# A change to a kernel

A Trainium2 kernel in raw Bass. Each change is traced through the code before it is run; then its result is given, and at the end why.

## The inputs

The reference program's inputs, by name, type and shape:

~~~text
x: float32 [4, 96, 56, 56]
L0_conv_w_qkv: float32 [144, 96]
L0_conv_w_proj: float32 [96, 48]
L0_conv_b_proj: float32 [96]
L1_conv_w_in: float32 [384, 96]
L1_conv_conv_w: float32 [192, 1, 3, 3]
L1_conv_conv_b: float32 [192]
L1_conv_x_proj_weight: float32 [8, 38, 192]
L1_conv_dt_projs_weight: float32 [8, 192, 6]
L1_conv_dt_projs_bias: float32 [8, 192]
L1_conv_A_logs: float32 [1536, 16]
L1_conv_Ds: float32 [1536]
L1_conv_ln_w: float32 [192]
L1_conv_ln_b: float32 [192]
L1_conv_w_out: float32 [96, 192]
L2_conv_w1: float32 [192, 96]
L2_conv_b1: float32 [192]
L2_conv_w2: float32 [96, 192]
L2_conv_b2: float32 [96]
L2_conv_ln_w: float32 [96]
L2_conv_ln_b: float32 [96]
L3_conv_in_proj_w: float32 [384, 96]
L3_conv_conv_w: float32 [192, 1, 3, 3]
L3_conv_conv_b: float32 [192]
L3_conv_x_proj_w: float32 [4, 38, 192]
L3_conv_dt_proj_w: float32 [4, 192, 6]
L3_conv_dt_proj_b: float32 [4, 192]
L3_conv_A_log: float32 [4, 192, 16]
L3_conv_Ds: float32 [4, 192]
L3_conv_ln_g: float32 [192]
L3_conv_ln_b: float32 [192]
L3_conv_c1_w: float32 [384, 192, 1, 1]
L3_conv_c1_b: float32 [384]
L3_conv_bn1_g: float32 [384]
L3_conv_bn1_b: float32 [384]
L3_conv_bn1_m: float32 [384]
L3_conv_bn1_v: float32 [384]
L3_conv_c2_w: float32 [384, 1, 3, 3]
L3_conv_c2_b: float32 [384]
L3_conv_bn2_g: float32 [384]
L3_conv_bn2_b: float32 [384]
L3_conv_bn2_m: float32 [384]
L3_conv_bn2_v: float32 [384]
L3_conv_c3_w: float32 [96, 384, 1, 1]
L3_conv_c3_b: float32 [96]
L3_conv_se1_w: float32 [48, 96]
L3_conv_se1_b: float32 [48]
L3_conv_se2_w: float32 [96, 48]
L3_conv_se2_b: float32 [96]
~~~

## The kernel

This version passes the check below. Parts that the changes do not touch are left out, as marked.

~~~python
from contextlib import ExitStack
import numpy as np
import concourse.bass as bass
from concourse import mybir
F32 = mybir.dt.float32
BF16 = mybir.dt.bfloat16
ALU = mybir.AluOpType
ACT = mybir.ActivationFunctionType
AX = mybir.AxisListType
H = W = 56
L = H * W
T = 448
NT = L // T
# ... lines 14 to 17 left out
        self.nc, self.D, self.names = nc, D, 0
        self.PS = ctx.enter_context(nc.psum_tensor("PS", [128, 8, 512], F32))
    def sb(self, ctx, name, shape, dt=F32):
        self.names += 1
        return ctx.enter_context(self.nc.sbuf_tensor(f"{name}_{self.names}", shape, dt))
# ... lines 23 to 55 left out
def rows8(ap):
    return ap.rearrange("p (a b) -> p a b", b=56)
def prologue(chip, ctx, D):
    K = {}
# ... lines 60 to 64 left out
        K[name] = chip.sb(ctx, name, shape, dt)
# ... lines 66 to 82 left out
            e.tensor_scalar(K["nident"][:], K["ident"][:], -1.0, None, ALU.mult)
# ... lines 84 to 104 left out
def bank7_uses():
    n = {}
    def use(*key):
        n[key] = len(n)
# ... lines 109 to 119 left out
    last = None
    for g in range(NG):
        b, h = divmod(g, 3)
        for at in range(NS):
            if last is not None:
                use("comb", *last)
                last = None
            m = g * NS + at - 3
            if m >= 0 and m % 13 == 12:
                last = divmod(m // 13, NT)
# ... lines 130 to 142 left out
def attention(chip, K, D, src, dst, scr):
    PS = chip.PS
    scale = float(C) ** -0.5
    B7 = bank7_uses()
    with ExitStack() as ctx:
        sb = lambda n, s, d=F32: chip.sb(ctx, n, s, d)
# ... lines 149 to 151 left out
        xres, xg = sb("xres", [C, 2, L]), sb("xg", [C, L])
# ... lines 153 to 183 left out
        def pe(e):
# ... lines 185 to 219 left out
            def rows(g, i):
# ... lines 221 to 223 left out
                tiles = range(4 * i, min(4 * i + 4, 25))
# ... lines 225 to 258 left out
            last = None
            for g in range(NG):
# ... lines 261 to 265 left out
                for at in range(NS):
# ... lines 267 to 278 left out
                    if last is not None:
                        combine(*last)
                        last = None
# ... lines 282 to 285 left out
                    elif m >= 0 and m % 13 == 12:
                        pv(m)
                        last = divmod(m // 13, NT)
# ... lines 289 to 304 left out
        def act(e):
            def prep(b, f):
                if f == 3:
# ... lines 308 to 311 left out
                    e.activation(parts[0][:], xg[:], ACT.Square, accum_out=v_).then_inc(gn_act, 1)
                elif f == 4:
                    e.wait_ge(b7_full, B7["norm", b, 4] + 1)
                    e.activation(r_, pm, ACT.Sqrt, bias=K["eps5"][0:C, :]).then_inc(b7_free, 1)
                elif 8 <= f < 8 + 2 * NT:
                    t = (f - 8) // 2
                    cols = slice(t * T, t * T + T)
                    if f % 2 == 0:
                        e.wait_ge(b7_full, B7["qk", b, t] + 1)
                        e.activation(parts[0][:, cols], PS[0:C, 7, 0:T], ACT.Copy).then_inc(qk_hi, 1)
                    else:
                        e.wait_ge(b7_free, B7["qk", b, t] + 1)
                        e.activation(parts[1][:, cols], rem[:, t % 2, :], ACT.Copy).then_inc(qk_mid, 1)
                elif f >= 8 + 2 * NT:
# ... lines 326 to 332 left out
                    e.activation(V[0:kn, b % 2, t, :, 0:16], PS[0:kn, 7, 0:48].rearrange("p (h d) -> p h d", h=3),
                                 ACT.Copy).then_inc(b7_free, 1)
            def rows(g, i):
# ... lines 336 to 338 left out
                e.activation(Q[g % NQ][96:99, q0:q0 + n], PS[0:3, 7, 0:n], ACT.Copy).then_inc(b7_free, 1)
            def out(m):
# ... lines 341 to 345 left out
                e.activation(ev[:, qc % 2, :], PS[:, 4, 0:T], ACT.Copy).then_inc(o_out, 1)
            def combine(g, qc):
# ... lines 348 to 350 left out
                e.activation(ost[:, g % 2, qc * T:qc * T + T], PS[0:32, 7, 0:T], ACT.Copy).then_inc(b7_free, 1)
# ... lines 352 to 355 left out
            last = None
            for g in range(NG):
                b, h = divmod(g, 3)
                for at in range(NS):
# ... lines 360 to 367 left out
                    if last is not None:
                        combine(*last)
                        last = None
                    if n >= 3 and (n - 3) % 13 == 12:
                        out(n - 3)
                        last = divmod((n - 3) // 13, NT)
# ... lines 374 to 381 left out
        def dve(e):
            def prep(b, f):
                x = xg[:]
                if f == 0:
                    e.wait_ge(xg_ld, 16 * (b + 1))
                    e.reduce_sum(s_, x, axis=AX.X).then_inc(gn_dve, 1)
# ... lines 388 to 396 left out
                elif f == 6:
                    e.wait_ge(gn_dve, 4 * b + 3)
                    e.tensor_scalar(x, x, s_, None, ALU.mult).then_inc(gn_dve, 1)
# ... lines 400 to 410 left out
            def maximum(g, u):
# ... lines 412 to 414 left out
                e.tensor_reduce(mx[0:qn, t, i:i + 1], PS[0:qn, 5 + n % 2, 0:T], AX.X, ALU.max).then_inc(mx_red, 1)
            def negative(g):
                steps = 5 * g
                e.wait_ge(mx_red, 175 * (g + 1))
                e.tensor_reduce(mr[:], mx[:], AX.X, ALU.max).then_inc(summed, 1)
                e.wait_ge(summed, steps + 1)
                e.tensor_scalar(mr[:], mr[:], -1.0, None, ALU.mult).then_inc(summed, 1)
# ... lines 422 to 431 left out
            def finish(g, what, qc):
# ... lines 433 to 437 left out
                elif what == "scale":
# ... lines 439 to 442 left out
                    e.tensor_tensor(oh[:, qc % 2, :], ost[0:16, g % 2, cols], rb[:, cols], ALU.mult).then_inc(scaled, 1)
# ... lines 444 to 486 left out
        def sp(e):
            def load_g(b):
                if b:
                    e.wait_ge(b7_full, B7["v", b - 1, 24] + 1)
                e.dma_start(xg[:], src[b]).then_inc(xg_ld, 16)
            def load(b):
                if b >= 2:
                    e.wait_ge(x_out[b % 2], 16 * NT * (b // 2))
                e.dma_start(xres[:, b % 2, :], src[b]).then_inc(x_ld[b % 2], 16)
# ... lines 496 to 533 left out
            for g in range(NG):
# ... lines 535 to 537 left out
                if h == 1 and b + 1 < NI:
                    load(b + 1)
# ... lines 540 to 557 left out
def pieces(order, j, w):
# ... lines 559 to 563 left out
    step, n1 = (w + 1, 56 - j8) if order == 2 else (w - 1, j8 + 1)
    wrap = -56 if order == 2 else 56
    out = [(j8, [[1, 8], [step, n1]], 0, [[56, 8], [1, n1]])]
    if n1 < 56:
        out.append((j8 + wrap + n1 * step, [[1, 8], [step, 56 - n1]], n1, [[56, 8], [1, 56 - n1]]))
# ... lines 569 to 571 left out
def mirrored(off, dims, ro, rd):
    back = lambda o, ds: o + sum((k - 1) * s for s, k in ds)
    return back(off, dims), [[-s, k] for s, k in dims], T - 1 - back(ro, rd), rd
class Layer:
    def __init__(self, pre, ratio, scans, width, dup):
        self.pre, self.ratio, self.scans, self.width, self.dup = pre, ratio, scans, width, dup
L1 = Layer("l1", False, [(0, False), (1, False), (0, True), (1, True), (2, False), (3, False), (2, True), (3, True)], 64, 8)
L3 = Layer("l3", True, [(0, False), (0, True), (1, False), (1, True)], 56, 0)
def edges(e, pad, done):
    e.memset(view(pad, 0, [[58 * 58, 3], [57 * 58, 2], [1, 58]]), 0.0)
    e.memset(view(pad, 58, [[58 * 58, 3], [58, 56], [57, 2]]), 0.0).then_inc(done, 1)
def taps(e, acc, pad, cw, c, t, done, group):
    o = rows8(acc)
    for k in range(9):
        dy, dx = k // 3, k % 3
        x = pad[:, c, 8 * t + dy:8 * t + dy + 8, dx:dx + 56]
        if k == 0:
            e.tensor_scalar(o, x, cw[:, c, 0:1], None, ALU.mult).then_inc(done, 1)
        else:
            e.wait_ge(done, 9 * group + k)
            e.scalar_tensor_tensor(out=o, in0=x, scalar=cw[:, c, k:k + 1], in1=o, op0=ALU.mult,
                                   op1=ALU.add).then_inc(done, 1)
class SplitTaps:
    RING = 4
    def __init__(self, sb, sems, pad, cw):
        self.tmp = sb("tmp", [128, self.RING, T])
        self.pad, self.cw = pad, cw
        self.made, self.used = sems("made"), sems("used")
    def act(self, e, c, t, g, j):
# ... lines 601 to 604 left out
        x = self.pad[:, c, 8 * t + j // 3:8 * t + j // 3 + 8, j % 3:j % 3 + 56]
        e.activation(rows8(self.tmp[:, n % self.RING, :]), x, ACT.Copy,
                     scale=self.cw[:, c, j:j + 1]).then_inc(self.made, 1)
    def pool(self, e, g, acc):
        for j in range(1, 9):
            n = 9 * g + j
            e.wait_ge(self.made, n + 1)
            if j > 1:
                e.wait_ge(self.used, 8 * g + j - 1)
            e.tensor_tensor(acc, self.tmp[:, (n - 1) % self.RING, :] if j == 1 else acc, self.tmp[:, n % self.RING, :],
# ... lines 615 to 625 stand in the diff
        cw, cb = sb("cw", [128, 3, 9]), sb("cb", [128, 3])
        diag = sb("diag", [128, 9, 128])
# ... lines 628 to 634 stand in the diff
        w_ld = sems("w_ld")
        x_ld = [sems("x_ld") for _ in range(2)]
        gn_sum, gn_mm, gn_mean, gn_act, gn_done = (sems(s) for s in ("gn_sum", "gn_mm", "gn_mean", "gn_act", "gn_done"))
        pad_zero, diag_ready = sems("pad_zero"), sems("diag_ready")
        full, drained = sems("full"), sems("drained")
        tapped, ready = sems("tapped"), sems("ready")
        split = SplitTaps(sb, sems, pad, cw)
        z_out = [sems("z_out") for _ in range(3)]
        def image(c, t):
            return view(xc, c * H * w + 8 * t * w, [[w, 8], [1, 56]])
        def rows_in(c, t):
            return NT * c + min(t + 1, NT - 1) + 1
        def pe(e):
            for i in range(2):
                s, m, v, r = (small[:, i, j:j + 1] for j in range(4))
                e.wait_ge(gn_sum, i + 1)
                e.matmul(PS[0:C, 4 + i, 0:1], K["gn"][:], s, start=True, stop=True).then_inc(gn_mm, 1)
                e.wait_ge(gn_act, 2 * i + 1)
# ... lines 653 to 678 stand in the diff
                                 ACT.Copy).then_inc(drained, 1)
                else:
                    if t:
                        e.wait_ge(z_out[c - 3], 16 * t)
                    e.activation(zst[:, c - 3, :], PS[:, n % 4, 0:T],
                                 ACT.Copy if lay.ratio else ACT.Silu).then_inc(drained, 1)
            def finish(who, g):
# ... lines 686 to 700 stand in the diff
                e.activation(junk[:], xg[i][:], ACT.Square, bias=m, scale=-1.0, accum_out=v).then_inc(gn_act, 1)
                e.wait_ge(gn_mm, 2 * i + 2)
                e.activation(r, PS[0:C, 6 + i, 0:1], ACT.Sqrt, bias=K["eps5"][0:C, :]).then_inc(gn_act, 1)
            e.wait_ge(w_ld, 48)
            for n in range(3):
                drain(n)
            at, where = 3, finishes(groups)
            for m in range(9 * len(groups["G"])):
                g, j = divmod(m, 9)
                c, t = groups["G"][g]
# ... lines 711 to 713 left out
                if j == 0:
                    e.wait_ge(drained, rows_in(c, t))
                split.act(e, c, t, g, j)
                if at < len(tiles):
                    drain(at)
# ... lines 719 to 725 stand in the diff
                s, m, v, r = (small[:, i, j:j + 1] for j in range(4))
                e.wait_ge(x_ld[i], 16)
                e.reduce_sum(s, xg[i][:], axis=AX.X).then_inc(gn_sum, 1)
                e.wait_ge(gn_mm, 2 * i + 1)
# ... lines 730 to 733 left out
                e.wait_ge(gn_mean, i + 1)
                e.tensor_scalar(xg[i][:], xg[i][:], m, s, ALU.subtract, ALU.mult).then_inc(gn_done, 1)
            e.wait_ge(w_ld, 48)
            for g, (c, t) in enumerate(groups["D"]):
# ... lines 738 to 744 stand in the diff
            for k in range(9):
                a = e.tensor_scalar(diag[:, k, :], K["ident"][:], cw[:, 2, k:k + 1], None, ALU.mult)
            a.then_inc(diag_ready, 1)
            for g in range(len(groups["G"])):
                if g >= 2:
                    e.wait_ge(ready, finished_after(groups, "G", g - 2))
# ... lines 751 to 757 stand in the diff
            for i in range(2):
# ... lines 759 to 766 stand in the diff
                e.wait_ge(z_out[c], 16 * NT)
        chip.stage(pe, act, dve, pool, sp)
# ... lines 769 to 788 stand in the diff
    ON_DVE = 1 if ratio else 2
    NBS = 5 if ratio else 6
    HB, YB, XB = (3, 4, 7) if ratio else (2, 4, 7)
    NA, NW = (4, 3) if ratio else (2, 0)
    NQS = NK * NT
# ... lines 794 to 800 stand in the diff
        k, j = divmod(q, NT)
        order, rev = lay.scans[k]
        return k, j, order, rev, (NT - 1 - j if rev else j)
    with ExitStack() as ctx:
        sb = lambda n, s, d=F32: chip.sb(ctx, n, s, d)
        xp = sb("xp", [128, 2, 3, 76])
        dw = sb("dw", [12, 2, 3, 128])
        A = sb("A", [128, NK, 3, 16])
        db = sb("db", [128, NK, 3])
        ds = sb("ds", [128, 3, NK])
        dsum = sb("dsum", [128, 3])
        xs, dl, du = sb("xs", [128, 3, T]), sb("dl", [128, 2, 3, T]), sb("du", [128, 2, 3, T])
        w1 = sb("w1", [128, 3, T])
        if ratio:
            cs = sb("cs", [128, 2, 3, T])
            one = K["one"][:, 0:1].broadcast_to([128, T])
# ... lines 817 to 820 left out
        dts, rows = sb("dts", [12, T]), sb("rows", [64, T])
# ... lines 822 to 827 left out
        c_ld, set_up, a_exp, y_init = sems("c_ld"), sems("set_up"), sems("a_exp"), sems("y_init")
        xp_ld = [sems("xp_ld") for _ in range(2)]
        x_full, x_free, xs_ready = sems("x_full"), sems("x_free"), sems("xs_ready")
# ... lines 831 to 833 left out
        du_ready, cs_ready = sems("du_ready"), sems("cs_ready")
        total_read = cs_ready if ratio else du_ready
# ... lines 836 to 838 left out
        def decay_at(u):
            return Ar[:, u % NA, :] if ratio else PS[:, u % NA, 0:T]
        def state_at(g, c):
            return PS[:, HB + c, 0:T] if c < ON_DVE else Hr[:, g % NH, c - ON_DVE, :]
        def logs(q):
            return cs[:, q % 2] if ratio else lg
        def pe(e):
            def proj(q):
# ... lines 847 to 849 left out
                if q:
                    e.wait_ge(x_free, use(q, "proj"))
                    e.wait_ge(total_read, 3 * q)
                for c in range(3):
# ... lines 854 to 872 stand in the diff
                elif 3 <= r < 6:
                    pre_delta(q, r - 3)
                elif r == 11:
                    total(q, 1)
            def prepare_late(q, r):
                if r == 9:
                    total(q, 0)
                elif r == 12:
                    total(q, 2)
            def gather_n(g):
                q, nn = divmod(g, 16)
                for c in range(3):
# ... lines 885 to 890 left out
                    e.matmul(PS[:, YB + c, 0:T], K["ident"][:], Hc[:, g % NHC, c, :], start=False,
                             stop=(nn == 15)).then_inc(y_done, 1)
            def seed(q, c):
# ... lines 894 to 898 left out
                for i, p in enumerate(pieces(order, jj, w)):
                    off, dims, ro, rd = mirrored(*p) if rev else p
                    e.matmul(view(PS[:, YB + c, :], ro, rd), K["ident"][:], view(yacc, c * n + off, dims),
# ... lines 902 to 914 left out
        def act(e):
            def gather(q, c):
                k, j, order, rev, jj = tile(q)
                if q:
                    e.wait_ge(x_full, use(q - 1, "proj") + 1)
                    e.wait_ge(du_ready, 3 * q)
                for off, dims, ro, rd in pieces(order, jj, w):
                    ro, rd = run_dims(ro, rd, rev)
                    a = e.activation(view(xs, c * T + ro, rd), view(xc, c * n + off, dims), ACT.Copy)
                a.then_inc(xs_ready, 1)
            def keep_rows(q):
                if q:
                    e.wait_ge(rows_out, 32 * q)
                e.activation(rows[:], PS[0:64, XB, 0:T], ACT.Copy).then_inc(x_free, 1)
            def keep_dts(q):
                if q:
                    e.wait_ge(x_full, use(q - 1, "delta", 2) + 1)
                e.wait_ge(x_full, use(q, "proj") + 1)
                e.activation(dts[:], PS[64:76, XB, 0:T], ACT.Copy)
            def absolute(q, c):
                s, k = q % 2, q // NT
# ... lines 936 to 945 stand in the diff
                e.activation(d, d, ACT.Exp, scale=-1.0).then_inc(expd, 1)
            def one_plus(q, c):
                e.wait_ge(expd, 3 * q + c + 1)
                if q:
                    e.wait_ge(x_full, use(q - 1, "total", c) + 1)
                e.activation(w1[:, c, :], du[:, q % 2, c, :], ACT.Identity, bias=K["one"][:]).then_inc(onep, 1)
            def minus_w(q, c):
                e.wait_ge(onep, 3 * q + c + 1)
                e.activation(w1[:, c, :], w1[:, c, :], ACT.Identity, scale=-1.0, bias=K["one"][:]).then_inc(minus, 1)
            def loga(q, c):
                e.wait_ge(expd, 3 * q + c + 1)
                if ratio and q:
                    e.wait_ge(cs_ready, 3 * q)
# ... lines 959 to 965 stand in the diff
                elif s == 7:
                    keep_dts(q)
                elif s == 8:
                    keep_rows(q)
# ... lines 970 to 975 left out
                elif not ratio and 19 <= s < 22:
                    one_plus(q, s - 19)
                elif not ratio and 22 <= s < 25:
                    minus_w(q, s - 22)
                elif not ratio and 25 <= s < 28:
                    loga(q, s - 25)
                elif s in (31, 35, 40):
                    delta(q, (31, 35, 40).index(s))
            def merge(q, c):
                k, j, order, rev, jj = tile(q)
                e.wait_ge(y_done, 48 * q + 45 + c + 1)
                for off, dims, ro, rd in pieces(order, jj, w):
                    ro, rd = run_dims(ro, rd, rev)
                    a = e.activation(view(yacc, c * n + off, dims), view(PS[:, YB + c, :], ro, rd), ACT.Copy)
                a.then_inc(y_free, 1)
            def decay(u):
                g, c = divmod(u, 3)
                q, nn = divmod(g, 16)
                e.wait_ge(x_free, use(q, "total", 2) + 1)
                if u >= NA:
                    e.wait_ge(s_done, u - NA + 1)
                e.activation(decay_at(u), dl[:, q % 2, c, :], ACT.Exp, scale=A[:, q // NT, c, nn:nn + 1]).then_inc(a_done, 1)
            def weight(u):
# ... lines 999 to 1003 left out
                e.activation(PS[:, u % NW, 0:T], cs[:, q % 2, c, :], ACT.Tanh, scale=A2[:, q // NT, c, nn:nn + 1],
                             bias=K["lneps"][:]).then_inc(w_done, 1)
            def keep_psum(g):
                nn = g % 16
                e.wait_ge(h_done, ON_DVE * (g + 1))
                e.activation(st[:, nn, 0:ON_DVE], PS[:, HB:HB + ON_DVE, T - 1], ACT.Copy).then_inc(st_done, 1)
            def keep_sbuf(g):
# ... lines 1011 to 1025 stand in the diff
                g, c = divmod(u, 3)
                q, r = divmod(g, 16)
                s = 3 * r + c
                if ratio and u + 2 < NU:
                    weight(u + 2)
# ... lines 1031 to 1039 left out
                if q + 1 < NQS:
                    prepare(q + 1, s)
                    if ratio and s == 24:
                        for i in range(3):
                            loga(q + 1, i)
                if c == 1:
                    keep_psum(g)
            for c in range(3):
                merge(NQS - 1, c)
        def dve(e):
# ... lines 1050 to 1056 stand in the diff
                    e.wait_ge(x_full, use(q - 1, "total", 2) + 1)
                e.tensor_scalar(w1[:], du[:, q % 2], 1.0, 1.0, ALU.add, ALU.subtract).then_inc(minus, 1)
            def cumsum(q, c):
                s = q % 2
                e.wait_ge(x_free, use(q, "total", c) + 1)
                if q:
# ... lines 1063 to 1069 stand in the diff
                    one_less(q)
                elif s in (32, 36, 41):
                    (cumsum if ratio else inputs)(q, (32, 36, 41).index(s))
            def input2(u):
                g, c = divmod(u, 3)
# ... lines 1075 to 1077 left out
                e.scalar_tensor_tensor(out=p, in0=p, scalar=1.0, in1=Tr[:, g % NTR, c, :], op0=ALU.add,
                                       op1=ALU.mult).then_inc(t2_done, 1)
            def scan(g, c):
# ... lines 1081 to 1083 left out
                if ratio:
# ... lines 1085 to 1093 left out
                e.tensor_tensor_scan(state_at(g, c), decay_at(u), PS[:, u % NW, 0:T] if ratio else Tr[:, g % NTR, c, :],
                                     0.0 if q % NT == 0 else st[:, nn, c:c + 1], ALU.mult, ALU.add).then_inc(s_done, 1)
            def project(g, c):
# ... lines 1097 to 1099 left out
                e.tensor_tensor(Hc[:, g % NHC, c, :], state_at(g, c), BC[:, g % NBS, 1, :], ALU.mult).then_inc(h_done, 1)
            e.wait_ge(c_ld, 48)
            if ratio:
                e.tensor_scalar(A2[:], A[:], 0.5, None, ALU.mult).then_inc(set_up, 1)
                e.wait_ge(set_up, 1)
# ... lines 1105 to 1116 stand in the diff
                q, r = divmod(g, 16)
                if ratio:
                    input2(3 * g + 1)
                scan(g, 0)
                if q + 1 < NQS:
                    prepare(q + 1, 3 * r)
                if ratio:
# ... lines 1124 to 1129 left out
                if ratio and g + 1 < NG:
# ... lines 1131 to 1139 left out
            for c in range(3):
                y, x = (view(t, c * n, [[w, H], [1, 56]]) for t in (yacc, xc))
                if ratio:
                    e.tensor_scalar(y, y, dsum[:, c:c + 1], None, ALU.add)
                else:
                    e.scalar_tensor_tensor(out=y, in0=x, scalar=dsum[:, c:c + 1], in1=y, op0=ALU.mult, op1=ALU.add)
        def pool(e):
            def inputs(q, c):
                s = q % 2
                e.wait_ge(x_free, use(q, "total", c) + 1)
                e.tensor_tensor(du[:, s, c, :], dl[:, s, c, :], xs[:, c, :], ALU.mult).then_inc(du_ready, 1)
            def prepare(q, r):
                if ratio and 11 <= r < 14:
                    inputs(q, r - 11)
            def input1(g):
                q = g // 16
                e.wait_ge(du_ready, 3 * (q + 1))
                e.wait_ge(bc_ld[g % NBS], 32 * (g // NBS + 1))
                if g >= NTR and ratio:
# ... lines 1159 to 1162 left out
                e.tensor_tensor(Tr[:, g % NTR], du[:, q % 2], b, ALU.mult).then_inc(t_done, 1)
            def project(g):
# ... lines 1165 to 1169 left out
                e.tensor_tensor(Hc[:, g % NHC, ON_DVE:3], Hr[:, g % NH], c_, ALU.mult).then_inc(hp_done, 1)
# ... lines 1171 to 1184 left out
        def sp(e):
            def load(k):
                s = k % 2
                if k >= 2:
                    e.wait_ge(x_full, use((k - 1) * NT - 1, "delta", 2) + 1)
                e.dma_start(xp[:, s], D[pre + "xp"][k]).then_inc(xp_ld[s], 16)
                e.dma_start(dw[:, s], D[pre + "dw"][k]).then_inc(xp_ld[s], 16)
            def put_rows(q):
                if q >= 2:
                    e.wait_ge(t_done, 16 * (q - 1))
                e.wait_ge(x_free, use(q, "proj") + 1)
                for i in range(2):
                    e.dma_start(bcd[q % 2, :, i, :], rows[32 * i:32 * i + 32, :]).then_inc(rows_out, 16)
            def spread(g):
# ... lines 1199 to 1201 left out
                if g >= NBS:
                    e.wait_ge(t_done, g - NBS + 1)
                    e.wait_ge(h_done, ON_DVE * (g - NBS + 1))
                    e.wait_ge(hp_done, g - NBS + 1)
# ... lines 1206 to 1214 stand in the diff
            for g in range(NG):
                q, r = divmod(g, 16)
                if q % NT == 0 and r == 0 and q // NT + 1 < NK:
                    load(q // NT + 1)
# ... lines 1219 to 1224 left out
class NormGate:
    def __init__(self, chip, sb, sems, K, yacc, w, zd, pair, lg, lb):
        self.PS, self.K, self.yacc, self.w = chip.PS, K, yacc, w
# ... lines 1228 to 1239 left out
    def dve_sum(self, e, t):
        s = rows8(self.ysum[:, t % 2, :])
# ... lines 1242 to 1251 left out
    def dve_centre(self, e, t):
        e.wait_ge(self.mean_mm, t + 1)
        for c in range(3):
            a = e.tensor_tensor(self.y(c, t), self.y(c, t), rows8(self.PS[:, 5, 0:T]), ALU.subtract)
        a.then_inc(self.centred, 1)
    def act_square(self, e, t):
# ... lines 1258 to 1260 left out
        for c in range(3):
            a = e.activation(rows8(self.sq[:, t % 2, c, :]), self.y(c, t), ACT.Square)
# ... lines 1263 to 1279 left out
    def act_root(self, e, t):
# ... lines 1281 to 1283 left out
        e.activation(self.sd[:, t % 2, :], self.PS[0:112, 6, 0:8], ACT.Sqrt,
                     bias=self.K["eps5"][0:112, :]).then_inc(self.rooted, 1)
# ... lines 1286 to 1290 left out
    def act_widen(self, e, t):
# ... lines 1292 to 1294 left out
        e.activation(self.wide[:, t % 2].rearrange("p q (i c) -> p (q i) c", i=2),
                     self.rs[:, t % 2, :].unsqueeze(2).broadcast_to([112, 8, 64]), ACT.Copy).then_inc(self.widened, 1)
# ... lines 1297 to 1323 left out
    def load(self, e, t):
        if t >= 2:
            e.wait_ge(self.gated, t - 1)
        e.dma_start(self.z[:, t % 2], self.src[:, :, t * T:t * T + T]).then_inc(self.z_ld[t % 2], 16)
def halves(e, wide, src, done):
    for i in range(2):
        e.dma_start(wide[64 * i:64 * i + 64, i], src[64 * i:64 * i + 64]).then_inc(done, 16)
def tail1(chip, K, D, pair, src, dst, yacc, zd):
    PS, w = chip.PS, L1.width
    with ExitStack() as ctx:
        sb = lambda n, s, d=F32: chip.sb(ctx, n, s, d)
# ... lines 1335 to 1405 left out
        def sp(e):
            def load(u):
                t, i = divmod(u, 2)
                if u >= 4:
                    e.wait_ge(added, u - 3)
                e.dma_start(xr[:, u % 4, :], src[2 * pair + i][:, t * T:t * T + T]).then_inc(x_ld[u % 4], 16)
# ... lines 1412 to 1434 left out
class Fold:
    def __init__(self, sb, sems, name, K, bias):
        self.K, self.bias = K, bias
        self.t, self.o = sb(name, [128, 4, 3]), sb(name + "o", [128, 2, 3])
        self.root, self.step = sems("root"), sems("step")
    def act(self, e):
        e.activation(self.o[:, 0], self.t[:, 3], ACT.Sqrt, bias=self.K["eps5"][:]).then_inc(self.root, 1)
    def dve(self, e):
        t, o = self.t, self.o
        e.wait_ge(self.root, 1)
        e.reciprocal(o[:, 1], o[:, 0]).then_inc(self.step, 1)
        e.wait_ge(self.step, 1)
        e.tensor_tensor(o[:, 0], o[:, 1], t[:, 0], ALU.mult).then_inc(self.step, 1)
        e.wait_ge(self.step, 2)
        e.tensor_tensor(o[:, 1], self.bias, t[:, 2], ALU.subtract).then_inc(self.step, 1)
        e.wait_ge(self.step, 3)
        e.tensor_tensor(o[:, 1], o[:, 1], o[:, 0], ALU.mult).then_inc(self.step, 1)
        e.wait_ge(self.step, 4)
        e.tensor_tensor(o[:, 1], o[:, 1], t[:, 1], ALU.add).then_inc(self.step, 1)
FREE = 4
TAIL_TAPS = ("DDP", "DDG", "DDP", "DDG", "DDG", "DGP", "DDG", "DDG", "DGP", "DDG", "DDG", "DDG", "DDG", "DGP")
def tap_group(who, k, c):
    return sum(t.count(who) for t in TAIL_TAPS[:k]) + TAIL_TAPS[k][:c].count(who)
def tap_groups(who, k):
    return sum(t.count(who) for t in TAIL_TAPS[:k + 1])
def tail3(chip, K, D, pair, src, dst, yacc, zd):
    PS, w = chip.PS, L3.width
    NK = 2 * NT
    with ExitStack() as ctx:
        sb = lambda n, s, d=F32: chip.sb(ctx, n, s, d)
        lg, lb = sb("lg", [128, 3]), sb("lb", [128, 3])
        b1, b2 = sb("b1", [128, 3]), sb("b2", [128, 3])
        w1, cw, w3 = sb("w1", [128, 2, 3, 384]), sb("cw", [128, 3, 9]), sb("w3", [128, 3, C])
        diag = sb("diag", [128, 9, 128])
        c3b, s1w, s1b = sb("c3b", [C, 1]), sb("s1w", [C, 48]), sb("s1b", [48, 1])
        s2w, s2b = sb("s2w", [48, C]), sb("s2b", [C, 1])
        pad = sb("pad", [128, 3, 58, 58])
        cv = sb("cv", [128, 2, 3, T])
        acc = sb("acc", [128, 2, 3, T])
# ... lines 1474 to 1476 left out
        folds = [Fold(sb, sems, f"bn{i + 1}", K, b[:]) for i, b in enumerate((b1, b2))]
        bn1, bn2 = (f.o for f in folds)
        norm = NormGate(chip, sb, sems, K, yacc, w, zd, pair, lg, lb)
        split = SplitTaps(sb, sems, pad, cw)
        l_ld, w1_zero, w1_ld, w_ld, x_ld = sems("l_ld"), sems("w1_zero"), sems("w1_ld"), sems("w_ld"), sems("x_ld")
        pad_zero, diag_ready = sems("pad_zero"), sems("diag_ready")
        full, drained, tapped = sems("full"), sems("drained"), sems("tapped")
# ... lines 1484 to 1496 left out
        NSB = tap_groups("D", FREE - 1)
# ... lines 1498 to 1500 left out
        def pe(e):
            def expand(k, c):
# ... lines 1503 to 1507 left out
                if u >= 4:
                    e.wait_ge(drained, u - 3)
# ... lines 1510 to 1512 left out
                a.then_inc(full, 1)
            def tap(k):
                t = k % NT
                u = place[k, "tap"]
                e.wait_ge(diag_ready, 1)
                e.wait_ge(drained, max(u - 3, place[k + 1 if t + 1 < NT else k, 2] + 1))
                for j in range(9):
                    dy, dx = j // 3, j % 3
                    a = e.matmul(PS[:, u % 4, 0:T], diag[:, j, :], pad[:, 2, 8 * t + dy:8 * t + dy + 8, dx:dx + 56],
                                 start=(j == 0), stop=(j == 8))
                a.then_inc(full, 1)
# ... lines 1524 to 1530 left out
            def squeeze(i):
                u = place["squeeze", i]
                e.wait_ge(pooled, i + 1)
                e.wait_ge(drained, u - 3)
                e.matmul(PS[0:48, u % 4, 0:1], s1w[:], sm[:], start=True, stop=True).then_inc(full, 1)
            def excite(i):
                u = place["excite", i]
                e.wait_ge(drained, u)
                e.matmul(PS[0:C, u % 4, 0:1], s2w[:], s1[:], start=True, stop=True).then_inc(full, 1)
# ... lines 1540 to 1560 left out
        def act(e):
            def drain(k, c):
                t = k % NT
                u = place[k, c]
                if u == 0:
                    e.wait_ge(pad_zero, 1)
                    e.wait_ge(folds[0].step, 5)
                if k >= NT:
                    e.wait_ge(tapped, 9 * tap_groups("D", min(k - NT + 1, NT - 1)))
# ... lines 1570 to 1578 left out
            def relu(k, c):
# ... lines 1580 to 1582 left out
                who, x = TAIL_TAPS[k][c], total_at(k, c)
# ... lines 1584 to 1591 left out
                a = e.activation(cv[:, v, c, :], x, ACT.Relu, scale=bn2[:, 0, c:c + 1],
                                 bias=bn2[:, 1, c:c + 1])
# ... lines 1594 to 1644 left out
        def dve(e):
# ... lines 1646 to 1654 left out
            def total(i):
# ... lines 1656 to 1700 left out
                        a = e.tensor_scalar(diag[:, k, :], K["ident"][:], cw[:, 2, k:k + 1], None, ALU.mult)
# ... lines 1702 to 1752 left out
def key_blocks(i, j):
    r0, nr, _, w = window(i, j)
    if i == 0:
        full = [(q, w * (4 * q - 3), 4 * w) for q in (1, 2, 3)]
# ... lines 1757 to 1763 left out
KINDS = {"mean": 0, "var": 0, "centre": 0, "stat": 1, "turn": 2}
# ... lines 1765 to 1774 left out
def local(chip, K, D, src, dst, scr):
    PS = chip.PS
    order, ahead, counts = {}, {}, [0, 0, 0]
    for b in range(NI):
        for s in range(NTL):
            for what in small_products(s):
                if what:
                    kind = KINDS[what[0]]
# ... lines 1783 to 1785 left out
    with ExitStack() as ctx:
        sb = lambda n, s, d=F32: chip.sb(ctx, n, s, d)
        W = dict(w1=sb("w1", [C, 192]), b1=sb("b1", [C, 2]), w2=sb("w2", [C, 2, C]), b2=sb("b2", [C, 1]),
                 l2lg=sb("lg", [C, 1]), l2lb=sb("lb", [C, 1]), mask=sb("mask", [112, 22, 28]),
                 cmu=sb("cmu", [C, 97]), stat=sb("stat", [97, 2]))
        w1, b1, w2, b2, lg, lb, mask, cmu, stat = W.values()
        xg = sb("xg", [C, L])
# ... lines 1793 to 1822 left out
        def full(name):
# ... lines 1824 to 1831 left out
        def pe(e):
            def before(b, what):
# ... lines 1834 to 1838 left out
                P = bank(b, name)
# ... lines 1840 to 1858 left out
            def similar(n):
                b, i, j = tile(n)
                ys, xs = keys(i, j)
# ... lines 1862 to 1942 left out
        def act(e):
            def before(b, what):
# ... lines 1945 to 1952 left out
                P = bank(b, name)
# ... lines 1954 to 2033 left out
        def dve(e):
            def total(b):
# ... lines 2036 to 2050 left out
            def mask_(n):
                b, i, j = tile(n)
                ys, xs = keys(i, j)
# ... lines 2054 to 2110 left out
            def bias(g):
# ... lines 2112 to 2186 left out
        def sp(e):
            def load(b):
                if b:
                    e.wait_ge(xn_ready, NT * b)
                    e.wait_ge(full("turn"), order[b - 1, ("turn", 5)] + 1)
                e.dma_start(xg[:], src[b]).then_inc(xg_ld, 16)
# ... lines 2193 to 2270 left out
def program(nc, D, x, out, stages=(0, 1, 2, 3)):
    with ExitStack() as ctx:
        chip = Chip(nc, ctx, D)
        K = prologue(chip, ctx, D)
# ... lines 2275 to 2345 left out
    for pre, s, win in (("l1", "L1_conv_", "w_in"), ("l3", "L3_conv_", "in_proj_w")):
# ... lines 2347 to 2373 left out
    D = {n: nc.dram_tensor(f"in_{n}", a.shape, F32, kind="ExternalInput").ap() for n, a in arrays.items()}
# ... lines 2375 to 2384 left out
~~~

## The check

Each version is built for the chip and then run in the instruction-level simulator with its race detector on. The run must end, and the outputs must be finite and agree with the reference within bounds. A version can fail by a data race, a semaphore race, a deadlock, NaN or inf, wrong values, a read of memory that it has not written, or a refusal by the build. The simulator fills memory that was never written with NaN and refuses most reads of bytes that still belong to an earlier tile.

## Change 1, to the kernel above

~~~diff
--- before.py
+++ after.py
@@ -615,11 +615,15 @@
                             ALU.add).then_inc(self.used, 1)
     def done(self, g):
         return 8 * g + 8
-FRONT_TAPS = ("DGDDGDD", "GDDGDDG", "DPDPGPP")
+FRONT_TAPS = ("DGDDGDD", "DDGDDGD", "PPGPDPP")
 def front(chip, K, D, lay, pair, src, xc, zd):
     PS, pre, w = chip.PS, lay.pre, lay.width
-    tiles = [(t, c) for c in range(3) for t in range(NT)] + [(t, c) for t in range(NT) for c in range(3, 6)]
     groups = {who: [(c, t) for c in range(3) for t in range(NT) if FRONT_TAPS[c][t] == who] for who in "DGP"}
+    tiles = [("x", t, c) for c in range(3) for t in range(NT)]
+    for n, (t, c) in enumerate((t, c) for t in range(NT) for c in range(3, 6)):
+        tiles.append(("z", t, c))
+        if n % 4 == 3 and n // 4 < len(groups["P"]):
+            tiles.append(("P",) + groups["P"][n // 4][::-1])
     with ExitStack() as ctx:
         sb = lambda n, s, d=F32: chip.sb(ctx, n, s, d)
         win = sb("win", [C, 384])
@@ -628,7 +632,7 @@
         xg = [sb(f"xg{i}", [C, L]) for i in range(2)]
         pad = sb("pad", [128, 3, 58, 58])
         zst = sb("zst", [128, 3, T])
-        acc, pacc = sb("acc", [128, 4, T]), sb("pacc", [128, 2, T])
+        pacc = sb("pacc", [128, 2, T])
         junk = sb("junk", [C, L], BF16)
         small = sb("small", [C, 2, 4])
         sems = Sems(chip, ctx)
@@ -653,26 +657,27 @@
                 e.matmul(PS[0:C, 6 + i, 0:1], K["gn"][:], v, start=True, stop=True).then_inc(gn_mm, 1)
             e.wait_ge(gn_done, 4)
             e.wait_ge(w_ld, 48)
-            for n, (t, c) in enumerate(tiles):
+            for n, (kind, t, c) in enumerate(tiles):
                 if n >= 4:
                     e.wait_ge(drained, n - 3)
-                for i in range(2):
-                    a = e.matmul(PS[64 * i:64 * i + 64, n % 4, 0:T], win[:, 64 * c:64 * c + 64],
-                                 xg[i][:, t * T:t * T + T], start=True, stop=True)
-                a.then_inc(full, 1)
-            e.wait_ge(diag_ready, 1)
-            for n, (c, t) in enumerate(groups["P"], len(tiles)):
-                e.wait_ge(drained, n - 3)
-                for k in range(9):
-                    dy, dx = k // 3, k % 3
-                    a = e.matmul(PS[:, n % 4, 0:T], diag[:, k, :], pad[:, c, 8 * t + dy:8 * t + dy + 8, dx:dx + 56],
-                                 start=(k == 0), stop=(k == 8))
+                if kind == "P":
+                    e.wait_ge(diag_ready, 1)
+                    for k in range(9):
+                        dy, dx = k // 3, k % 3
+                        a = e.matmul(PS[:, n % 4, 0:T], diag[:, k, :], pad[:, c, 8 * t + dy:8 * t + dy + 8, dx:dx + 56],
+                                     start=(k == 0), stop=(k == 8))
+                else:
+                    for i in range(2):
+                        a = e.matmul(PS[64 * i:64 * i + 64, n % 4, 0:T], win[:, 64 * c:64 * c + 64],
+                                     xg[i][:, t * T:t * T + T], start=True, stop=True)
                 a.then_inc(full, 1)
         def act(e):
             def drain(n):
-                t, c = tiles[n]
+                kind, t, c = tiles[n]
                 e.wait_ge(full, n + 1)
-                if c < 3:
+                if kind == "P":
+                    e.activation(image(c, t), rows8(PS[:, n % 4, 0:T]), ACT.Silu, bias=cb[:, c:c + 1]).then_inc(drained, 1)
+                elif kind == "x":
                     if n == 0:
                         e.wait_ge(pad_zero, 1)
                     e.activation(pad[:, c, 1 + 8 * t:9 + 8 * t, 1:57], rows8(PS[:, n % 4, 0:T]),
@@ -686,15 +691,11 @@
                 c, t = groups[who][g]
                 if who == "D":
                     e.wait_ge(tapped, 9 * (g + 1))
-                    x, done = acc[:, g % 4, :], ready
-                elif who == "G":
+                    x = PS[:, 4 + g % 4, 0:T]
+                else:
                     e.wait_ge(split.used, split.done(g))
-                    x, done = pacc[:, g % 2, :], ready
-                else:
-                    n = len(tiles) + g
-                    e.wait_ge(full, n + 1)
-                    x, done = PS[:, n % 4, 0:T], drained
-                e.activation(image(c, t), rows8(x), ACT.Silu, bias=cb[:, c:c + 1]).then_inc(done, 1)
+                    x = pacc[:, g % 2, :]
+                e.activation(image(c, t), rows8(x), ACT.Silu, bias=cb[:, c:c + 1]).then_inc(ready, 1)
             for i in range(2):
                 s, m, v, r = (small[:, i, j:j + 1] for j in range(4))
                 e.wait_ge(gn_mean, i + 1)
@@ -719,7 +720,7 @@
                     at += 1
                 for who, k in where.get(m, []):
                     finish(who, k)
-            for who, k in where["last"]:
+            for who, k in where.get("last", []):
                 finish(who, k)
         def dve(e):
             for i in range(2):
@@ -738,7 +739,7 @@
                 e.wait_ge(drained, rows_in(c, t))
                 if g >= 4:
                     e.wait_ge(ready, finished_after(groups, "D", g - 4))
-                taps(e, acc[:, g % 4, :], pad, cw, c, t, tapped, g)
+                taps(e, PS[:, 4 + g % 4, 0:T], pad, cw, c, t, tapped, g)
         def pool(e):
             edges(e, pad, pad_zero)
             e.wait_ge(w_ld, 48)
@@ -751,7 +752,7 @@
                 split.pool(e, g, pacc[:, g % 2, :])
             if lay.dup:
                 e.wait_ge(ready, len(groups["D"]) + len(groups["G"]))
-                e.wait_ge(drained, len(tiles) + len(groups["P"]))
+                e.wait_ge(drained, len(tiles))
                 for c in range(3):
                     e.tensor_copy(view(xc, c * H * w + 56, [[w, 56], [1, 8]]), view(xc, c * H * w, [[w, 56], [1, 8]]))
         def sp(e):
@@ -759,8 +760,8 @@
                 e.dma_start(xg[i][:], src[2 * pair + i]).then_inc(x_ld[i], 16)
             for t, k in ((win, "win"), (cw, "cw"), (cb, "cb")):
                 e.dma_start(t[:], D[pre + k]).then_inc(w_ld, 16)
-            for n, (t, c) in enumerate(tiles):
-                if c >= 3:
+            for n, (kind, t, c) in enumerate(tiles):
+                if kind == "z":
                     e.wait_ge(drained, n + 1)
                     e.dma_start(zd[pair, :, c - 3, t * T:t * T + T], zst[:, c - 3, :]).then_inc(z_out[c - 3], 16)
             for c in range(3):
@@ -769,20 +770,20 @@
         sems.zero()
 def finishes(groups):
     out, last = {}, 9 * len(groups["G"]) - 1
-    for who, step, late in (("D", 5.4, 4), ("G", 9, 4)):
+    for who, late in (("D", 6), ("G", 4)):
         for g in range(len(groups[who])):
-            m = int(step * (g + 1)) + late
+            m = (last + 1) * (g + 1) // len(groups[who]) + late
             out.setdefault(m if m <= last else "last", []).append((who, g))
-    out.setdefault("last", []).extend(("P", g) for g in range(len(groups["P"])))
     return out
 def finished_after(groups, who, g):
     where, n = finishes(groups), 0
     for m in list(range(9 * len(groups["G"]))) + ["last"]:
         for k in where.get(m, []):
-            n += k[0] != "P"
+            n += 1
             if k == (who, g):
                 return n
 NHC, NTR, NH = 3, 3, 3
+FIRST = [3, 4, 5, 7, 8] + [s for c in range(3) for s in (10 + 3 * c, 11 + 3 * c, 12 + 3 * c, 19 + c, 22 + c, 25 + c)] + [31, 35, 40]
 def scans(chip, K, D, lay, pair, xc, yacc, bcd):
     PS, pre, w = chip.PS, lay.pre, lay.width
     NK, ratio = len(lay.scans), lay.ratio
@@ -794,7 +795,8 @@
     NG = 16 * NQS
     NU = 3 * NG
     n = H * w
-    X = PS[:, XB, 0:T]
+    def X(q, c):
+        return PS[:, (XB, HB, 2 if ratio else HB + 1)[c] if q == 0 else XB, 0:T]
     def use(q, what, c=0):
         return 7 * q + {"proj": 0, "delta": 1, "total": 4}[what] + c
     def tile(q):
@@ -854,19 +856,19 @@
                     a = e.matmul(PS[0:76, XB, 0:T], xp[:, k % 2, c, :], xs[:, c, :], start=(c == 0), stop=(c == 2))
                 a.then_inc(x_full, 1)
             def pre_delta(q, c):
-                e.wait_ge(x_free, use(q, "delta", c))
-                e.matmul(X, dw[:, q // NT % 2, c, :], dts[:], start=True, stop=True).then_inc(x_full, 1)
+                e.wait_ge(x_free, use(q, "delta", c if q else 0))
+                e.matmul(X(q, c), dw[:, q // NT % 2, c, :], dts[:], start=True, stop=True).then_inc(x_full, 1)
             def total(q, c):
-                s = q % 2
-                e.wait_ge(x_free, use(q, "total", c))
+                s, X_ = q % 2, X(q, c)
+                e.wait_ge(x_free, use(q, "total", c) if q else use(q, "delta", c) + 1)
                 e.wait_ge(minus, q + 1 if ratio else 3 * q + c + 1)
-                if c:
+                if c and q:
                     e.wait_ge(total_read, 3 * q + c)
-                e.matmul(X, K["ident"][:], du[:, s, c, :], start=True, stop=False)
-                e.matmul(X, K["nident" if ratio else "ident"][:], w1[:, c, :], start=False, stop=False)
+                e.matmul(X_, K["ident"][:], du[:, s, c, :], start=True, stop=False)
+                e.matmul(X_, K["nident" if ratio else "ident"][:], w1[:, c, :], start=False, stop=False)
                 e.wait_ge(logd, 3 * q + c + 1)
-                e.matmul(X, K["ident"][:], logs(q)[:, c, :], start=False, stop=False)
-                e.matmul(X, K["ident"][:], dl[:, s, c, :], start=False, stop=True).then_inc(x_full, 1)
+                e.matmul(X_, K["ident"][:], logs(q)[:, c, :], start=False, stop=False)
+                e.matmul(X_, K["ident"][:], dl[:, s, c, :], start=False, stop=True).then_inc(x_full, 1)
             def prepare(q, r):
                 if r == 2:
                     proj(q)
@@ -936,10 +938,10 @@
                 if q >= 2:
                     e.wait_ge(t_done, 16 * (q - 1))
                 e.wait_ge(x_full, use(q, "delta", c) + 1)
-                e.activation(du[:, s, c, :], X, ACT.Abs, bias=db[:, k, c:c + 1])
+                e.activation(du[:, s, c, :], X(q, c), ACT.Abs, bias=db[:, k, c:c + 1])
             def positive(q, c):
                 s, k = q % 2, q // NT
-                e.activation(dl[:, s, c, :], X, ACT.Relu, bias=db[:, k, c:c + 1]).then_inc(x_free, 1)
+                e.activation(dl[:, s, c, :], X(q, c), ACT.Relu, bias=db[:, k, c:c + 1]).then_inc(x_free, 1)
             def expo(q, c):
                 d = du[:, q % 2, c, :]
                 e.wait_ge(x_free, use(q, "delta", c) + 1)
@@ -959,7 +961,7 @@
                 e.activation(logs(q)[:, c, :], du[:, q % 2, c, :], ACT.Ln, bias=K["one"][:]).then_inc(logd, 1)
             def delta(q, c):
                 e.wait_ge(x_full, use(q, "total", c) + 1)
-                e.activation(dl[:, q % 2, c, :], X, ACT.Copy).then_inc(x_free, 1)
+                e.activation(dl[:, q % 2, c, :], X(q, c), ACT.Copy).then_inc(x_free, 1)
             def prepare(q, s):
                 if 3 <= s < 6:
                     gather(q, s - 3)
@@ -1011,15 +1013,17 @@
                 nn = g % 16
                 e.wait_ge(s_done, 3 * g + 3)
                 e.activation(st[:, nn, ON_DVE:3], Hr[:, g % NH, :, T - 1], ACT.Copy).then_inc(st_done, 1)
-            e.wait_ge(c_ld, 48)
             if not ratio:
-                e.activation(A[:], A[:], ACT.Exp).then_inc(a_exp, 1)
                 e.preload_act_table_set("natural_log_exp_and_others")
-            for s in range(48):
+            for s in range(48) if ratio else FIRST:
+                if s == 10:
+                    e.wait_ge(c_ld, 48)
                 prepare(0, s)
                 if ratio and s == 24:
                     for c in range(3):
                         loga(0, c)
+            if not ratio:
+                e.activation(A[:], A[:], ACT.Exp).then_inc(a_exp, 1)
             e.wait_ge(set_up, 3 if ratio else 1)
             made = 0
             for u in range(-2, NU):
@@ -1050,7 +1054,7 @@
             def inputs(q, c):
                 s = q % 2
                 e.wait_ge(x_free, use(q, "total", c) + 1)
-                e.tensor_tensor(du[:, s, c, :], X, xs[:, c, :], ALU.mult).then_inc(du_ready, 1)
+                e.tensor_tensor(du[:, s, c, :], X(q, c), xs[:, c, :], ALU.mult).then_inc(du_ready, 1)
             def one_less(q):
                 e.wait_ge(expd, 3 * (q + 1))
                 if q:
@@ -1063,7 +1067,7 @@
                     e.wait_ge(cs_ready, 3 * q)
                 if q >= 2:
                     e.wait_ge(w_done, 48 * (q - 1))
-                e.tensor_tensor_scan(cs[:, s, c, :], one, X, 0.0 if q % NT == 0 else cs[:, 1 - s, c, T - 1:T],
+                e.tensor_tensor_scan(cs[:, s, c, :], one, X(q, c), 0.0 if q % NT == 0 else cs[:, 1 - s, c, T - 1:T],
                                      ALU.mult, ALU.add).then_inc(cs_ready, 1)
             def prepare(q, s):
                 if ratio and s == 22:
@@ -1105,12 +1109,12 @@
                 e.tensor_scalar(A[:], A[:], -1.0, None, ALU.mult).then_inc(set_up, 1)
                 e.wait_ge(set_up, 2)
                 e.tensor_scalar(A2[:], A2[:], -1.0, None, ALU.mult).then_inc(set_up, 1)
-            else:
-                e.wait_ge(a_exp, 1)
-                e.tensor_scalar(A[:], A[:], -1.0, None, ALU.mult).then_inc(set_up, 1)
             e.reduce_sum(dsum[:], ds[:], axis=AX.X)
             for s in range(48):
                 prepare(0, s)
+            if not ratio:
+                e.wait_ge(a_exp, 1)
+                e.tensor_scalar(A[:], A[:], -1.0, None, ALU.mult).then_inc(set_up, 1)
             if ratio:
                 input2(0)
             for g in range(NG):
@@ -1206,9 +1210,9 @@
                 for m in range(2):
                     e.dma_start(BC[64 * m:64 * m + 64, g % NBS],
                                 bcd[q % 2, 16 * m + nn:16 * m + nn + 1].broadcast_to([64, 2, T])).then_inc(bc_ld[g % NBS], 16)
-            for t, k in ((A, "A"), (db, "db"), (ds, "ds")):
+            load(0)
+            for t, k in ((db, "db"), (A, "A"), (ds, "ds")):
                 e.dma_start(t[:], D[pre + k]).then_inc(c_ld, 16)
-            load(0)
             put_rows(0)
             for g in range(min(NBS - 1, NG)):
                 spread(g)
~~~

### Trace

1. Hunks in order.
- FRONT_TAPS and `tiles`: new D/G/P assignment; `tiles` entries become (kind, t, c), with P tiles interleaved.
- `acc` (SBUF) dropped, `pacc` kept.
- Front PE: P products inside the main loop, banks n%4, waits on `diag_ready`, `drained`.
- Front ACT: `drain` handles P; `finish` reads D from PSUM 4+g%4 and G from `pacc`, all on `ready`.
- Front DVE: taps accumulate in PS banks 4..7. Pool: final `drained` target. SP: filter on "z".
- `finishes`/`finished_after`: new schedule, without P.
- Scans: `FIRST`; X becomes X(q, c), three banks at q=0; waits in `pre_delta` and `total`.
- Scans ACT: `c_ld` wait at s==10, A's Exp after preparation. DVE: negation of A after preparation. SP: load(0) first, then db, A, ds.

2. Counts. Row 0 "DGDDGDD" gives D t=0,2,3,5,6 and G t=1,4; row 1 "DDGDDGD" gives D t=0,1,3,4,6 and G t=2,5; row 2 "PPGPDPP" gives P t=0,1,3,5,6, G t=2, D t=4. So D=11, G=5, P=5, and all P have c=2. `n % 4 == 3` holds at n=3,7,11,15,19, so all five P tiles are inserted; reversing (c,t) gives (t,c). Total: 21+21+5=47. The diag is built from `cw[:, 2, k:k + 1]`, which matches c=2.

3. Does a P product read undrained pad rows? The first P is n=25 and waits `drained` >= 22. The first 21 drains are all x tiles, so pad is complete. Later P tiles wait for more. Pool builds diag after `edges` and `w_ld`, before its G loop, so `diag_ready` depends on no drain. Bank 25%4=1 was last used by tile 21, whose drain is the 22nd. Closed.

4. ACT loop. Three drains come first, then 45 trips, each draining one tile while `at < len(tiles)`: 44 remaining tiles fit in 45 trips. At m=0, G[0] is (0,1): rows_in = min(2,6)+1 = 3, and three tiles are drained beforehand. Formerly G[0]=(0,1) needed 3 as well. Does `e.wait_ge(drained, rows_in(c, t))` hang ACT on its own drains? Lines 711 to 713, between `c, t = groups["G"][g]` and `if j == 0:`, are left out and may advance `at`. G[0] needs no such advance: by the printed lines it waits for 3 and three are drained, so this is closed. Later groups are covered: G[1]=(0,4) needs 6 at m=9 with at least 12 drained; G[2]=(1,2) needs 11 at m=18; G[3]=(1,5) needs 14 at m=27; G[4]=(2,2) needs 18 at m=36.

5. Finish schedule. D: m=45(g+1)//11+6 gives 10,14,18,22,26,30,34,38,42, then 46 and 51, both "last". G: 13,22,31,40, then 49 as "last". DVE group 4 waits for D0 (m=10), while ACT needs D4 only at m=26. Group 10 waits for D6 (m=34). Pool G2 waits for G0: the order D0, G0 makes the count 2. Pool G4 waits for G2: D0,G0,D1,D2,D3,G1,D4,D5,G2 makes 9. The temporaries' ring has 4 slots; ACT reaches G4's products after m=31, so G2 is finished by then. At (1,6), rows_in is 14; at (2,4), 20; both are reached by drains that do not wait on these taps. No cycle.

6. Taps in PSUM. DVE writes fp32 at banks 4..7; `scalar_tensor_tensor` reads pad from SBUF and one PSUM input, within the one-PSUM-input rule of the Trainium skill's PSUM page. Each step after the first waits `done`. ACT reads bank 4+g%4 after `tapped` 9(g+1), while DVE moves to another bank; returning to it waits for D(g-4). Could the normalisation products collide? They use 4+i and 6+i, but a tap waits `drained` >= 2, and ACT's first drain follows both Sqrt reads, while PE's tiles follow `gn_done` 4. Closed. PE stays on 0..3.

7. Front end. `drained` now reaches 47 and `ready` 16, which are pool's two totals. SP skips x and P by kind and waits n+1 for z. zst reuse still waits `z_out`. `acc` has no remaining printed use in front.

8. Scans, q=0 banks. Non-ratio: X = 7,2,3; ratio: 7,3,2. x_free: keep_rows 1, positives 2,3,4, deltas 5,6,7. All `pre_delta` at q=0 wait 1. ACT issues keep_dts before keep_rows, and its queue is strict FIFO, so dts is ready and bank 7 read. `total(0,c)` waits 1+c+1 = 2,3,4: the positive that read the same bank. Skipping `total_read` for c>0 is safe, since the banks differ. proj(1) still waits x_free 7 and total_read 3, so bank 7 has been read by everyone. At q=1, X is bank 7 and every wait has its old value.

9. Who next writes the borrowed banks? Non-ratio banks 2 and 3 are states, written by DVE's scan after its own `inputs(0, 1)` and `inputs(0, 2)`, which wait for ACT's delta through x_free 6 and 7. Ratio bank 3 is likewise the DVE state, after cumsum. Ratio bank 2 is a weight bank: ACT's `weight(2)` writes it and reads `cs[:, 0, 2]`. Its wait is in lines 999 to 1003, left out. The value it reads is made by cumsum(0,2), the last reader of bank 2, so any wait protecting that operand also protects the bank. weight(0) and weight(1) use banks 0 and 1. Non-ratio decay is on banks 0 and 1. Y banks 4..6 are apart.

10. FIRST. It holds 3,4,5,7,8; per c six steps; then 31,35,40. The printed branches place one_plus at 19+c, minus_w at 22+c, loga at 25+c. The absolute/positive/expo branches are left out in 970 to 975. In the old single bank, positive(c) had to precede absolute(c+1), and a stride of 3 over 10..18 fits that. With it each c runs abs, positive, exp, one_plus, minus, log, every operand made before use. PE supplies x_full 2,3,4 without any of them beyond keep_rows, and totals 5,6,7 after minus and logd. No circular wait.

11. A and constants. ACT waits `c_ld` 48 at s==10, present in both lists, before absolute's first db read. 48 is the full sum of three DMAs, so their order is immaterial. Does moving the Exp hang? ACT finishes its deltas with no DVE wait at q=0 in the non-ratio path, runs Exp, then waits set_up. DVE finishes inputs(0), waits `a_exp`, negates, and signals. The first decay read of A follows set_up. The ratio path keeps DVE's early set_up values. The preloaded natural-log-exp set holds Exp too, as the Trainium skill's ScalarE page says.

12. du overwrite at q=0: `inputs(0, c)` waits x_free for the delta, hence after total(0,c), which follows logd and minus. One_less in the ratio path is covered by minus >= 1. Closed.

13. Weighing. Every traced access is ordered. The riskiest new access is the q=0 total in a borrowed bank, closed by `use(q, "delta", c) + 1`. No printed line establishes a fault, so the forecast is a pass, with a reservation for the left-out lines.

Verdict before the run: it passes the check (chance of passing: 80 in 100).

### Result

The version passed the check. It also gave the right result on a Trainium2 chip.

## Why change 1 passed

A near version read memory that it had not written, or went out of bounds:

~~~text
RuntimeError: Attempt to read data for sbuf tensor xc_81 (id: 52) accessed memory that's potentially conflicting with
  - Q3_30 (line 22, 
~~~

From that version to this one:

~~~diff
--- before.py
+++ after.py
@@ -623,6 +623,6 @@
     for n, (t, c) in enumerate((t, c) for t in range(NT) for c in range(3, 6)):
         tiles.append(("z", t, c))
-        if n % 5 == 4 and n // 5 < len(groups["P"]):
-            tiles.append(("P",) + groups["P"][n // 5][::-1])
+        if n % 4 == 3 and n // 4 < len(groups["P"]):
+            tiles.append(("P",) + groups["P"][n // 4][::-1])
     with ExitStack() as ctx:
         sb = lambda n, s, d=F32: chip.sb(ctx, n, s, d)
~~~

The weak spot is the insertion of P tiles in `front`. The change removes the separate P loop on the PE queue, the P branch of `finish` and the `("P", g)` entries of `finishes`. A P group that never enters `tiles` is therefore never computed or drained, and its part of `xc` stays unwritten. "PPGPDPP" gives five P groups, all with c=2, at t = 0, 1, 3, 5 and 6. The z counter `n` runs from 0 to 20.

`if n % 4 == 3 and n // 4 < len(groups["P"])` fires at 3, 7, 11, 15 and 19: five insertions, 47 tiles. The near version's `n % 5 == 4` fires at 4, 9, 14 and 19. A fifth would need n=24, so the group (2, 6) is lost and 46 tiles remain. Every count follows `len(tiles)`, Pool's `e.wait_ge(drained, len(tiles))` included, so nothing hangs. The message fits: a read of `xc_81` met bytes that still belong to `Q3_30`. It does not name the reading instruction; the lost rows of c=2, t=6 are the likely place. The rule against reading another tile's bytes comes from the check; the count comes from the code.

Tile order is also safe: the first P is entry 25 and waits for `drained` 22, after all 21 x drains.

The trace in hindsight. Step 2 decided it: it counted five P groups and five insertions at n=3, 7, 11, 15, 19, which is exactly what the near version lacks, though the trace did not name a missing insertion as the danger. Step 3 closed the order of pad and diag. Step 4 closed the wait before G[0], whose `rows_in` is 3 against three earlier drains; the pass agrees that no hang occurs. Step 10 rested on left-out branches for absolute, positive and expo, and step 9 on the left-out wait of `weight`; the pass bears both out for this schedule without showing the lines.

To carry over. When a separate loop over a group is folded into another loop by a modulus, count the insertions over the real range of the counter and compare with the group's size, since totals taken from the merged list stay consistent when an entry is missing.
